# A change to a kernel

A Trainium2 kernel in raw Bass. Each change is traced through the code before it is run; then its result is given, and at the end why.

## The inputs

From the reference program:

~~~python
kernel_name = 'mk_decoder_postln_d2_seqx_r8_7ba2c5'
~~~

The reference program's inputs, by name, type and shape:

~~~text
x: float32 [4, 256, 128]
ctx_512: float32 [4, 1601, 64]
L0_attn_Wq: float32 [128, 128]
L0_attn_bq: float32 [128]
L0_attn_Wk: float32 [128, 128]
L0_attn_bk: float32 [128]
L0_attn_Wv: float32 [128, 128]
L0_attn_bv: float32 [128]
L0_attn_Wo: float32 [128, 128]
L0_attn_bo: float32 [128]
L0_xattn_Wk: float32 [128, 128]
L0_xattn_bk: float32 [128]
L0_xattn_Wq: float32 [128, 128]
L0_xattn_bq: float32 [128]
L0_xattn_Wv: float32 [128, 128]
L0_xattn_bv: float32 [128]
L0_xattn_Wck: float32 [64, 128]
L0_xattn_bck: float32 [128]
L0_xattn_Wcq: float32 [128, 128]
L0_xattn_bcq: float32 [128]
L0_xattn_Wcv: float32 [64, 128]
L0_xattn_bcv: float32 [128]
L0_xattn_Wp: float32 [128, 128]
L0_xattn_bp: float32 [128]
L0_ffn_Wg: float32 [8, 128]
L0_ffn_W1: float32 [8, 256, 128]
L0_ffn_b1: float32 [8, 256]
L0_ffn_W2: float32 [8, 256, 128]
L0_ffn_b2: float32 [8, 256]
L0_ffn_W3: float32 [8, 128, 256]
L0_ffn_b3: float32 [8, 128]
L1_attn_w_in: float32 [128, 256]
L1_attn_b_in: float32 [256]
L1_attn_w_gx: float32 [8, 32, 16]
L1_attn_b_gx: float32 [128]
L1_attn_w_ga: float32 [8, 32, 16]
L1_attn_b_ga: float32 [128]
L1_attn_a_real_param: float32 [128]
L1_attn_a_imag_param: float32 [128]
L1_attn_w_out: float32 [256, 128]
L1_attn_b_out: float32 [128]
L1_xattn_Wq: float32 [128, 128]
L1_xattn_bq: float32 [128]
L1_xattn_Wk: float32 [64, 128]
L1_xattn_bk: float32 [128]
L1_xattn_Wv: float32 [64, 128]
L1_xattn_bv: float32 [128]
L1_ffn_w1_w: float32 [512, 128]
L1_ffn_w1_s: float32 [512]
L1_ffn_w2_w: float32 [512, 128]
L1_ffn_w2_s: float32 [512]
L1_ffn_h1_w: float32 [512, 512]
L1_ffn_h1_s: float32 [512]
L1_ffn_h2_w: float32 [512, 512]
L1_ffn_h2_s: float32 [512]
L1_ffn_w3_w: float32 [128, 512]
L1_ffn_w3_s: float32 [128]
~~~

## The kernel

This version passes the check below. Parts that the changes do not touch are left out, as marked.

~~~python
from contextlib import ExitStack
import numpy as np
import concourse.bass as bass
from concourse import mybir
ALU = mybir.AluOpType
ACT = mybir.ActivationFunctionType
AX = mybir.AxisListType
F32 = mybir.dt.float32
BF16 = mybir.dt.bfloat16
F32R = mybir.dt.float32r
U32 = mybir.dt.uint32
NB, TQ, C = 4, 256, 128
T = NB * TQ
H, HD = 16, 8
TK, CC = 1601, 64
NKT = (TK + 127) // 128
KLAST = TK - 128 * (NKT - 1)
NG = H // 4
NU = NB * NG
NST = NKT + 2
ROWS = 6 * HD
KROWS = ROWS + 2
GROUP = 64
VW = HD + 1
E, DFF = 8, 256
HID = 512
CH = 512
NCH = T // CH
# ... lines 29 to 32 left out
SLOTS = 4
# ... lines 34 to 37 left out
EXP_LN = "natural_log_exp_and_others"
# ... lines 39 to 42 left out
    at, views = 0, []
# ... lines 44 to 57 left out
def decoder_program(nc, a, out):
    persistent = ExitStack()
    with persistent:
# ... lines 61 to 65 left out
        def sems(stack, *names):
            made = [sem_owner[0].enter_context(nc.semaphore(n)) for n in names]
            if sem_owner[0] is first_sems:
                first_named.extend(made)
            return made
        X = keep("X", [C, T])
        R = keep("R", [C, T])
        base = keep("base", [128, a["base"].shape[1]])
        mean_out, averager, ident, biases = columns_of(base, [C, C, 128, len(BIAS_COLUMNS)])
        ctx_t = keep("ctx_t", [128, NB, TK])
        col = {n: biases[:, i:i + 1] for i, n in enumerate(BIAS_COLUMNS)}
        kc_scr = nc.dram_tensor("kc_scr", [3, NB, 128, TK], BF16).ap()
        xs_scr = {n: nc.dram_tensor(f"{n}_scr", [NB, 6, 128, TQ], BF16).ap() for n in ("ks", "qs", "qc")}
        exp_scr = nc.dram_tensor("exp_scr", [E, 2, 128, 3 * DFF], F32).ap()
        comb_scr = nc.dram_tensor("comb_scr", [E, T], F32).ap()
        def ln_parts(stack, tag, psum_c, psum_v, r_ready, apart=False, buffers=None):
            sq, lnv, rstd = buffers or [stack.enter_context(nc.sbuf_tensor(f"{tag}_{n}", [C, T], F32)) for n in ("sq", "ln", "rstd")]
# ... lines 83 to 115 left out
        def slot(name, shape, dt):
            return slots_scope.enter_context(nc.sbuf_tensor(name, shape, dt))
        kc = [slot(f"kc{s}", [128, 2, TK], BF16) for s in range(SLOTS)]
        ks = [slot(f"ks{s}", [128, 2, TQ], BF16) for s in range(SLOTS)]
        qq = [slot(f"qq{s}", [128, 2, 2, TQ], BF16) for s in range(SLOTS)]
        masks_b = slot("masks_b", [128, 3, 2, 128], BF16)
# ... lines 122 to 124 left out
        def held(scope, name, shape, dt=F32):
            return scope.enter_context(nc.sbuf_tensor(name, shape, dt))
# ... lines 127 to 135 left out
        with ExitStack() as first_scope:
            att_w = held(first_scope, "att_w", [128, a["att_w"].shape[1]])
            qt, kt, qsq, ksq = (held(first_scope, n, [C, T]) for n in ("qt", "kt", "qsq", "ksq"))
            ksum = held(first_scope, "ksum", [128, 8])
            v0 = held(first_scope, "v0", [128, 8, C + 1])
            e1 = held(first_scope, "e1", [128, 2, 2 * TQ])
            p0 = held(first_scope, "p0", [128, NB, 2 * TQ])
            rden = held(first_scope, "rden", [128, 8])
            masks_f = held(first_scope, "masks_f", [128, 3, 2, 128])
            ln1_buffers = [held(first_scope, f"ln1_{n}", [C, T]) for n in ("ln", "rstd")]
        o_all = held(outputs_scope, "o_all", [128, NU, 2 * TQ])
        with ExitStack() as st:
            prob = held(st, "prob", [128, P_RING, 4, TQ])
            with ExitStack() as parts_scope:
                proj_w = held(parts_scope, "proj_w", [128, a["proj_w"].shape[1]])
                hi, mid, low = (held(parts_scope, n, [C, 2, TK], BF16) for n in ("hi", "mid", "low"))
# ... lines 152 to 155 left out
            vst = held(st, "vst", [128, NB, NG, NKT, 4 * VW])
            vss = held(st, "vss", [128, NB, NG, 2, 4 * VW])
# ... lines 158 to 160 left out
            ps = st.enter_context(nc.psum_tensor("ps1", [128, 8, 512], F32))
            s1 = ps[:, 4:8, :].rearrange("p (n e) k -> p n e k", e=2)
            s2 = ps[:, 0:S2_RING, :]
            o_ps = ps[:, S2_RING, :]
            wq0, wk0, wv0, wo0, bv0, half_neg, neg_col = columns_of(att_w, [C] * 6 + [1])
# ... lines 166 to 183 stand in the diff
            X_KINDS = ("qc", "qs", "ks")
            x_out = {n: sems(st, *[f"{n}_out{b}" for b in range(NB)]) for n in X_KINDS}
            SLOT_INC, SELF_INC, MAX_INC = 16 * 8, 16 * 4, 16 * 4
            (den_in, den_done, s1_ready, s1_read, pm_done, nm_ready, m1_done, mrow_ready, s2_ready, exp_done, av_done,
             o_zero, o_copied) = sems(st, "den_in", "den_done", "s1_ready", "s1_read", "pm_done", "nm_ready",
# ... lines 189 to 195 stand in the diff
            for gi, (kind, n) in enumerate(groups):
# ... lines 197 to 204 stand in the diff
                if kind == "kc":
                    return [buf[:, n % 2, c0:c0 + w] for buf in (hi, mid, low)]
                if kind == "ks":
                    return [xk[:, part, c0:c0 + w] for part in range(3)]
                return [xq[:, part, ("qc", "qs").index(kind), c0:c0 + w] for part in (1, 2, 0)]
# ... lines 210 to 220 stand in the diff
                else:
                    engine.wait_ge(v_act, n - DVE_VALUES + 1)
            by_chunk = ps[:, 4:8, :].rearrange("p (c k) n -> p c k n", k=2)
            pe_ln, pe_ln2, act_ln, act_ln2, dve_ln, x_ready = ln_parts(st, "ln1", by_chunk[:, :, 0], by_chunk[:, :, 1], g_r,
                                                                       buffers=(qsq, *ln1_buffers))
            s1_order = []
            for m in range(NU):
# ... lines 228 to 242 left out
            def head_rows(e, rows=ROWS):
                return slice(GROUP * e, GROUP * e + rows)
# ... lines 245 to 257 stand in the diff
                            at, row = GROUP * e, 32 * g + 16 * e
                            for part, r0, copies in ((0, 0, 3), (1, 3, 2), (2, 5, 1)):
                                src = kc_scr[part, b, row:row + 16, :].rearrange("(c j) t -> c (j t)", j=2)
                                sp.dma_start(kc[s][at + HD * r0:at + HD * (r0 + copies)],
                                             src.unsqueeze(0).to_broadcast([copies, HD, 2 * TK])).then_inc(slot_in[s], 16)
                    def split_out(kind, b):
                        j = last_piece[groups.index((kind, b // 2))]
                        sp.wait_ge(j_hi, j + 1)
                        sp.wait_ge(j_mid, j + 1)
                        sp.wait_ge(*lows(j))
                        q = slice(b * TQ, (b + 1) * TQ)
# ... lines 269 to 276 left out
                    def load_split(kind, m):
                        s, b, g = m % SLOTS, m // NG, m % NG
                        if g == 0:
                            sp.wait_ge(x_out[kind][b], 16 * 3)
                        for e in range(2):
                            at, row = GROUP * e, 32 * g + 16 * e
                            dst = ks[s][at:at + ROWS] if kind == "ks" else qq[s][at:at + ROWS, ("qc", "qs").index(kind)]
                            src = xs_scr[kind][b, :, row:row + 16, :].rearrange("r (c j) t -> r c (j t)", j=2)
                            sp.dma_start(dst, src).then_inc(slot_in[s] if kind == "qc" else self_in[s], 16)
                    def max_rows(m):
                        s = m % SLOTS
                        sp.wait_ge(mrow_ready, m + 1)
                        for e in range(2):
                            for part in range(2):
# ... lines 291 to 327 stand in the diff
                            if m:
                                sp.wait_ge(av_done, NST * m)
                            load_context(n)
                            for kind in X_KINDS:
                                load_split(kind, n)
                    sp.wait_ge(o_copied, NU - 1)
                    sp.dma_start(den[:, 0, :], o_all[HD:128:32, 0:NU - 1, :]).then_inc(den_in, 16)
                    sp.wait_ge(den_done, 5)
                    for part in range(3):
                        sp.dma_start(rden_rows[4 * part:4 * part + 4, 0:NU - 1, :], den_part[:, part, :]).then_inc(rden_in, 16)
# ... lines 338 to 359 stand in the diff
                    for s in range(2):
                        pool.wait_ge(j_out[s], 16 * 6)
                    for e in range(E):
                        r = e % 2
                        if e >= 2:
                            pool.wait_ge(parts_left[r], 32 * (e // 2))
                        pool.dma_start(raw[r][:], a["wexp"][e, :, 0:3 * DFF]).then_inc(raw_in, 16)
# ... lines 367 to 371 left out
                        for part, src in enumerate((raw_high[r], raw_low[r])):
                            pool.dma_start(exp_scr[e, part], src[:].bitcast(F32)).then_inc(parts_left[r], 16)
# ... lines 374 to 377 left out
                def _(pe):
                    def keys(j):
                        gi, c0, w = pieces[j]
                        kind, n = groups[gi]
                        if j >= 2:
                            pe.wait_ge(j_rem, j - 1)
                        if kind == "kc":
                            pe.wait_ge(ld_ctx[n], 16)
                            pe.matmul(ps[:, j % 2, 0:w], wck, ctx_t[:, n, c0:c0 + w], start=True, stop=True).then_inc(j_ps, 1)
                        else:
                            pe.wait_ge(x_ready, n + 1)
                            pe.matmul(ps[:, j % 2, 0:w], wx[kind], X[:, c0:c0 + w], start=True, stop=True).then_inc(j_ps, 1)
                    def values(n):
# ... lines 391 to 396 left out
                        for i in range(count):
                            if t0 is None:
                                last = pe.matmul(ps[:, 2 + n % 2, i * w:(i + 1) * w],
                                                 X[:, (2 * b + i) * 128:(2 * b + i + 1) * 128], wv_x, start=True, stop=True)
# ... lines 401 to 403 left out
                                last = pe.matmul(ps[0:k, 2 + n % 2, i * w:(i + 1) * w],
                                                 ctx_t[:, b, t * 128:t * 128 + k], wcv, start=True, stop=True)
# ... lines 406 to 411 stand in the diff
                                      start=True, stop=False)
                            last = pe.matmul(o, half_neg, qsq[:, q], start=False, stop=True)
# ... lines 414 to 419 stand in the diff
                                                 p0[:, b, t * TQ + i * 128:t * TQ + (i + 1) * 128], v0[:, 2 * b + t, :],
                                                 start=(t == 0), stop=(t == 1))
                        last.then_inc(g_o, 1)
                    def turn(c):
                        pe.wait_ge(g_otok, 2 * c + 2)
                        for i in range(4):
                            last = pe.transpose(ps[:, 4 + 2 * c, i * 128:(i + 1) * 128], o_tok[:, 4 * c + i, :], ident)
                        last.then_inc(g_t, 1)
                    def project(c):
# ... lines 429 to 493 stand in the diff
                            done = pe.matmul(o, ident_b[rows, half, :], mask[rows, half, :].unsqueeze(1).to_broadcast([64, 2, 128]),
                                             start=False, stop=(half == 1), skip_group_check=True)
                        return done
                    def score_part(m, i, e):
# ... lines 498 to 500 left out
                        if i < 12:
                            jt, c = i // 3, i % 3
                            j, t = jt // 2, jt % 2
                            return pe.matmul(bank, qq[s][rows, 0, j, t * 128:(t + 1) * 128], kc[s][rows, j, c * 512:(c + 1) * 512],
# ... lines 505 to 549 left out
                    def outputs(n, t):
# ... lines 551 to 570 left out
                    def scores_and_half(g, h):
# ... lines 572 to 587 left out
                        if h == NU * HALVES:
                            turn_maxima(NU - 1)
# ... lines 590 to 624 stand in the diff
                        act.wait_ge(j_ps, j + 1)
                        wait_parts_left(act, j)
                        if kind == "kc":
                            act.activation(parts_of(j)[0], ps[:, j % 2, 0:w], ACT.Copy).then_inc(j_hi, 1)
                        else:
                            act.activation(parts_of(j)[0], ps[:, j % 2, 0:w], ACT.Identity,
                                           bias=col[x_bias[kind]]).then_inc(j_hi, 1)
                    def middle(j):
                        act.wait_ge(j_rem, j + 1)
                        act.activation(parts_of(j)[1], rem[:, j % 2, 0:pieces[j][2]], ACT.Copy).then_inc(j_mid, 1)
                    def values(n):
                        act.wait_ge(v_ps, n + 1)
                        b, t0, count = values_order[n]
                        k = 128 if t0 + count < NKT else KLAST
# ... lines 639 to 644 stand in the diff
                                           ACT.Exp, bias=ksum[:, 2 * b + t:2 * b + t + 1], scale=2.0).then_inc(g_e1, 1)
                        act.wait_ge(g_e1, 2 * (b + 1))
                        act.activation(p0[:, b, :], e1[:, b % 2, :], ACT.Exp).then_inc(g_p, 1)
# ... lines 648 to 688 stand in the diff
                    for g in range(NU * NST):
                        n, t = g // NST, g % NST
# ... lines 691 to 693 left out
                        for e in range(2):
                            k = 2 * g + e
                            if e == 0 and g >= P_RING:
                                act.wait_ge(av_done, g - P_RING + 1)
                            act.wait_ge(s2_ready, k + 1)
# ... lines 699 to 716 stand in the diff
                        dve.wait_ge(j_hi, j + 1)
                        if j >= 2:
                            dve.wait_ge(j_mid, j - 1)
                            dve.wait_ge(*lows(j - 2))
                        high = parts_of(j)[0]
                        if kind == "kc":
                            dve.tensor_tensor(rem[:, j % 2, 0:w], ps[:, j % 2, 0:w], high, ALU.subtract).then_inc(j_rem, 1)
                        else:
                            dve.scalar_tensor_tensor(out=rem[:, j % 2, 0:w], in0=ps[:, j % 2, 0:w], scalar=col[x_bias[kind]],
                                                     in1=high, op0=ALU.add, op1=ALU.subtract).then_inc(j_rem, 1)
                    def low_part(j):
                        dve.wait_ge(j_mid, j + 1)
                        dve.tensor_tensor(parts_of(j)[2], rem[:, j % 2, 0:pieces[j][2]], parts_of(j)[1],
                                          ALU.subtract).then_inc(x_low, 1)
                    def values(n):
                        dve.wait_ge(v_ps, n + 1)
                        if values_order[n][0] == "x":
                            b = values_order[n][1]
                            dve.tensor_tensor(vss[:, b], ps[:, 2 + n % 2, 0:2 * H * VW].rearrange(
                                "p (t g n) -> p g t n", t=2, g=NG), bv_x.rearrange("p (g n) -> p g n", g=NG).unsqueeze(
                                    2).to_broadcast([128, NG, 2, 4 * VW]), ALU.add).then_inc(v_sb, 1)
                            return
                        b, t0, count = values_order[n]
                        k = 128 if t0 + count < NKT else KLAST
                        dve.tensor_copy(vst[0:k, b, :, t0:t0 + count, :], ps[0:k, 2 + n % 2, 0:count * H * VW].rearrange(
                            "p (t g n) -> p g t n", t=count, g=NG)).then_inc(v_sb, 1)
                    def divide(b):
                        o = ps[:, 4 + b, 0:2 * (C + 1)].rearrange("p (i n) -> p i n", i=2)
                        dve.wait_ge(g_o, b + 1)
                        dve.reciprocal(rden[:, 2 * b:2 * b + 2].unsqueeze(2), o[:, :, C:C + 1]).then_inc(g_rden, 1)
                        dve.wait_ge(g_rden, b + 1)
                        dve.tensor_tensor(o_tok[:, 2 * b:2 * b + 2, :], o[:, :, 0:C],
                                          rden[:, 2 * b:2 * b + 2].unsqueeze(2).to_broadcast([128, 2, C]),
                                          ALU.mult).then_inc(g_otok, 1)
                    def residual(c):
                        dve.wait_ge(g_wo, c + 1)
# ... lines 753 to 795 stand in the diff
                        banks = s1[:, n % 2, :, :]
                        if i < 12:
                            jt, c = i // 3, i % 3
                            dve.tensor_reduce(pm[:, m % 2, c, :, jt], banks, AX.X, ALU.max).then_inc(s1_read, 1)
                        elif i == 12:
                            dve.tensor_reduce(pm[:, m % 2, 3, :, :], banks[:, :, 0:4 * KLAST].rearrange("p e (i n) -> p e i n", i=4),
                                              AX.X, ALU.max).then_inc(s1_read, 1)
# ... lines 803 to 819 left out
                    for m in range(NU):
                        for i in range(HALVES):
# ... lines 822 to 829 stand in the diff
                            dve.memset(o_ps, 0.0).then_inc(o_zero, 1)
                    row(NU - 1)
                    dve.wait_ge(den_in, 16)
                    reciprocals(dve, den, den_part, den_done)
        def right(name, shape, dt=F32):
            return persistent.enter_context(nc.sbuf_tensor(name, shape, dt, side="right"))
        up_w = [[right(f"up_{part}{s}", [128, 2 * DFF], F32R) for part in ("high", "low")] for s in range(2)]
        down_w = [[right(f"down_{part}{s}", [128, DFF], F32R) for part in ("high", "low")] for s in range(2)]
        exp_bias = [right(f"exp_bias{s}", [128, 2 * (DFF // 128)]) for s in range(2)]
        up_in, down_in = ([persistent.enter_context(nc.semaphore(f"{n}_in{s}")) for s in range(2)] for n in ("up", "down"))
# ... lines 840 to 842 left out
def emit_rest(nc, a, out, keep, sems, first_sems, first_named, ln_parts, X, R, ctx_t, col, o_all, scopes, later, rden_rows, rden_in, experts, b3,
# ... lines 844 to 846 left out
    def load_up(sp, e, s):
        for part in range(2):
            src = parts_of_all[part, bass.ds(e, 1), :, 0:2 * DFF].rearrange("o p n -> (o p) n")
            sp.dma_start(up_w[s][part][:].bitcast(F32), src).then_inc(up_in[s], 16)
        sp.dma_start(exp_bias[s][:], a["wexp"][bass.ds(e, 1), :, 3 * DFF:].rearrange("o p n -> (o p) n")).then_inc(up_in[s], 16)
    def load_down(sp, e, s):
        for part in range(2):
            src = parts_of_all[part, bass.ds(e, 1), :, 2 * DFF:].rearrange("o p n -> (o p) n")
            sp.dma_start(down_w[s][part][:].bitcast(F32), src).then_inc(down_in[s], 16)
    with ExitStack() as st:
        def sb(name, shape, dt=F32):
            return st.enter_context(nc.sbuf_tensor(name, shape, dt))
# ... lines 859 to 874 left out
        ps = st.enter_context(nc.psum_tensor("ps3", [128, 8, 512], F32))
# ... lines 876 to 878 left out
        pe_ln, pe_ln2, act_ln, act_ln2, dve_ln, x_ready = ln_parts(st, "ln2", ps[:, 4:6, :], ps[:, 6:8, :], r_ready)
# ... lines 880 to 997 left out
    with ExitStack() as st:
        def sb(name, shape, dt=F32):
            return st.enter_context(nc.sbuf_tensor(name, shape, dt))
# ... lines 1001 to 1007 left out
        hh = [sb(f"hh_{part}", [128, 4, CH], F32R) for part in ("high", "low")]
        xa = [sb(f"x4_{part}", [C, T], F32R) for part in ("high", "low")]
        ps = st.enter_context(nc.psum_tensor("ps4", [128, 8, 512], F32))
# ... lines 1011 to 1013 left out
        pe_ln, pe_ln2, act_ln, act_ln2, dve_ln, x_ready = ln_parts(st, "ln3", ps[:, 0:2, :], ps[:, 2:4, :], r_ready)
# ... lines 1015 to 1150 left out
                        def low_part(k):
                            dve.wait_ge(high_done, n + (s * NT + k + 1))
                            dve.tensor_tensor(hh[1][:, k, :], whole[:, k, :], hh[0][:, k, :],
                                              ALU.subtract).then_inc(h_done, 1)
# ... lines 1155 to 1165 left out
    with ExitStack() as st:
        def sb(name, shape, dt=F32):
            return st.enter_context(nc.sbuf_tensor(name, shape, dt))
# ... lines 1169 to 1172 left out
        v.update(t5=v["thi"], t6=v["tlo"], sq=v["ga"], carry=carry)
# ... lines 1174 to 1176 left out
        ps = st.enter_context(nc.psum_tensor("ps5", [128, 8, 512], F32))
# ... lines 1178 to 1180 left out
        pe_ln, pe_ln2, act_ln, act_ln2, dve_ln, x_ready = ln_parts(st, "ln4", ps[:, 0:2, :], ps[:, 2:4, :], r_ready)
# ... lines 1182 to 1334 left out
    with ExitStack() as st:
        def sb(name, shape, dt=F32):
            return st.enter_context(nc.sbuf_tensor(name, shape, dt))
# ... lines 1338 to 1344 left out
        qk_high, qk_low = (sb(f"qk_{part}", [2 * CC, T], F32R) for part in ("high", "low"))
# ... lines 1346 to 1352 left out
        rden = sb("rden6", [C, 2, TQ])
        att = sb("att6", [C, 2, TQ])
        s1 = st.enter_context(nc.psum_tensor("s1_6", [128, 4, 512], F32))
# ... lines 1356 to 1362 left out
        pe_ln, pe_ln2, act_ln, act_ln2, dve_ln, x_ready = ln_parts(st, "ln5", s1[:, 0:2, :], s1[:, 2:4, :], r_ready)
# ... lines 1364 to 1431 left out
                def outputs(b, p):
                    k = b * PAIRS + p
                    pe.wait_ge(exp_done, k + 1)
                    for t in range(2 * p, min(2 * p + 2, NKT)):
                        m = 128 if t < NKT - 1 else KLAST
                        last = pe.matmul(o_ps[0:CC + 1, 0:TQ], ctx_k[0:m, b, t, :], prob[0:m, k % 3, t % 2, :],
                                         start=(t == 0), stop=(t == NKT - 1))
                    last.then_inc(av_done, 1)
# ... lines 1440 to 1544 left out
    with ExitStack() as st:
        def sb(name, shape, dt=F32):
            return st.enter_context(nc.sbuf_tensor(name, shape, dt))
        NM = HID // 128
        xa = [sb(f"x7_{n}", [C, T], F32R) for n in ("high", "low")]
# ... lines 1550 to 1553 left out
        place += [[sb(f"h_{part}{n}", [128, NM, CH], F32R) for part in ("high", "low")] for n in (1, 2)]
# ... lines 1555 to 1557 left out
        ps = st.enter_context(nc.psum_tensor("ps7", [128, 8, 512], F32))
# ... lines 1559 to 1561 left out
        pe_ln, pe_ln2, act_ln, _, dve_ln, x_ready, act_log, act_exp = ln_parts(
            st, "ln6", ps[:, 2:4, :], ps[:, 4:6, :], r_ready, apart=True)
# ... lines 1564 to 1677 left out
BIAS_COLUMNS = ("bq0", "bk0", "bo0", "bks", "bqs", "bqc", "bp", "eps", "a_real", "one", "b_in0", "b_in1", "bgx", "bga",
# ... lines 1679 to 1701 left out
        bias = value_columns(f[name][None])
# ... lines 1703 to 1757 left out
    for n, src in (("s1", "w1_s"), ("s2", "w2_s"), ("sh1", "h1_s"), ("sh2", "h2_s")):
# ... lines 1759 to 1774 left out
~~~

## The check

Each version is built for the chip and then run in the instruction-level simulator with its race detector on. The run must end, and the outputs must be finite and agree with the reference within bounds. A version can fail by a data race, a semaphore race, a deadlock, NaN or inf, wrong values, a read of memory that it has not written, or a refusal by the build. The simulator fills memory that was never written with NaN and refuses most reads of bytes that still belong to an earlier tile.

## Change 1, to the kernel above

~~~diff
--- before.py
+++ after.py
@@ -166,18 +166,19 @@
             wck, wx_ks, wx_qs, wx_qc, wcv, wv_x, bv_x = columns_of(proj_w, [C] * 4 + [H * VW] * 3)
             o_tok = qt[:].rearrange("p (t n) -> p t n", t=8)
             o_chan = kt
-            (ld_att, ld_base, ld_proj, ld_x, ones_set, filled, masks_cast) = sems(
-                st, "ld_att", "ld_base", "ld_proj", "ld_x", "ones_set", "filled", "masks_cast")
+            (ld_qk, ld_att, ld_bias, ld_base, ld_proj, ones_set, filled, masks_cast) = sems(
+                st, "ld_qk", "ld_att", "ld_bias", "ld_base", "ld_proj", "ones_set", "filled", "masks_cast")
+            ld_x = sems(st, "ld_x0", "ld_x1")
             ld_masks, later_in, raw_in, *parts_left = (persistent.enter_context(nc.semaphore(n)) for n in (
                 "ld_masks", "later_in", "raw_in", "parts_left0", "parts_left1"))
+            j_out = [persistent.enter_context(nc.semaphore(n)) for n in ("j_out0", "j_out1")]
             ld_ctx = sems(st, *[f"ld_ctx{b}" for b in range(NB)])
-            (g_qk, g_qk_sb, g_sq, g_ksum, g_ksum_sb, g_v, g_v_sb, g_s, g_e1, g_p, g_o, g_rden, g_otok, g_t, g_ochan,
+            (g_qk, g_qk_sb, g_ksq, g_qsq, g_ksum, g_ksum_sb, g_v, g_v_sb, g_s, g_e1, g_p, g_o, g_rden, g_otok, g_t, g_ochan,
              g_wo, g_r) = sems(st, *[f"g_{n}" for n in (
-                 "qk", "qk_sb", "sq", "ksum", "ksum_sb", "v", "v_sb", "s", "e1", "p", "o", "rden", "otok", "t", "ochan",
+                 "qk", "qk_sb", "ksq", "qsq", "ksum", "ksum_sb", "v", "v_sb", "s", "e1", "p", "o", "rden", "otok", "t", "ochan",
                  "wo", "r")])
             (j_ps, j_hi, j_rem, j_mid, c_low, x_low, v_ps, v_sb, v_act) = sems(
                 st, "j_ps", "j_hi", "j_rem", "j_mid", "c_low", "x_low", "v_ps", "v_sb", "v_act")
-            j_out = sems(st, "j_out0", "j_out1")
             slot_in = sems(st, *[f"slot_in{s}" for s in range(SLOTS)])
             self_in = sems(st, *[f"self_in{s}" for s in range(SLOTS)])
             max_in = sems(st, *[f"max_in{s}" for s in range(SLOTS)])
@@ -189,7 +190,7 @@
                                                "m1_done", "mrow_ready", "s2_ready", "exp_done", "av_done", "o_zero", "o_copied")
             rden_in = persistent.enter_context(nc.semaphore("rden_in"))
             (raw_split,) = sems(st, "raw_split")
-            groups = [("kc", 0), ("kc", 1), ("qc", 0), ("qs", 0), ("ks", 0), ("qc", 1), ("qs", 1), ("ks", 1), ("kc", 2), ("kc", 3)]
+            groups = [("kc", 0), ("qc", 0), ("qs", 0), ("ks", 0), ("qc", 1), ("qs", 1), ("ks", 1), ("kc", 1), ("kc", 2), ("kc", 3)]
             wx = {"ks": wx_ks, "qs": wx_qs, "qc": wx_qc}
             x_bias = {"ks": "bks", "qs": "bqs", "qc": "bqc"}
             pieces = []
@@ -197,8 +198,7 @@
                 pieces += [(gi, c0, min(512, TK - c0)) for c0 in range(0, TK, 512)] if kind == "kc" else [(gi, n * CH, CH)]
             last_piece = [max(j for j, p in enumerate(pieces) if p[0] == gi) for gi in range(len(groups))]
             is_ctx = [groups[p[0]][0] == "kc" for p in pieces]
-            X_PIECES = [j for j in range(len(pieces)) if not is_ctx[j]]
-            LATE = X_PIECES[-1] + 1
+            FIRST_X, SECOND_X, SECOND_KEYS, LATE_KEYS = 4, 7, 10, 14
             def parts_of(j):
                 gi, c0, w = pieces[j]
                 kind, n = groups[gi]
@@ -210,11 +210,14 @@
             def wait_parts_left(engine, j):
                 if is_ctx[j] and groups[pieces[j][0]][1] >= 2:
                     engine.wait_ge(j_out[groups[pieces[j][0]][1] % 2], 16 * 3)
+            def low_on_dve(j):
+                return FIRST_X <= j < SECOND_X
             def lows(j):
-                return (c_low if is_ctx[j] else x_low), sum(is_ctx[i] == is_ctx[j] for i in range(j + 1))
+                return (x_low if low_on_dve(j) else c_low), sum(low_on_dve(i) == low_on_dve(j) for i in range(j + 1))
             ctx_values = {b: [(b, t0, min(3, NKT - t0)) for t0 in range(0, NKT, 3)] for b in range(NB)}
-            values_order = [*ctx_values[0], *ctx_values[1], *[("x", b) for b in range(NB)], *ctx_values[2], *ctx_values[3]]
+            values_order = [*ctx_values[0], *[("x", b) for b in range(NB)], *ctx_values[1], *ctx_values[2], *ctx_values[3]]
             DVE_VALUES = 1 + max(n for n, v in enumerate(values_order) if v[0] == "x")
+            LATE_VALUES = DVE_VALUES + 3
             def wait_values_out(engine, n):
                 if n < DVE_VALUES:
                     engine.wait_ge(v_sb, n + 1)
@@ -245,13 +248,6 @@
             with nc.Block() as block:
                 @block.sync
                 def _(sp):
-                    def parts_out(b):
-                        j = last_piece[groups.index(("kc", b))]
-                        sp.wait_ge(j_hi, j + 1)
-                        sp.wait_ge(j_mid, j + 1)
-                        sp.wait_ge(*lows(j))
-                        for part, src in enumerate((hi, mid, low)):
-                            sp.dma_start(kc_scr[part, b], src[:, b % 2, :]).then_inc(j_out[b % 2], 16)
                     def load_context(m):
                         s, b, g = m % SLOTS, m // NG, m % NG
                         for e in range(2):
@@ -291,37 +287,31 @@
                                 at = GROUP * e + ROWS + part
                                 sp.dma_start(qq[s][at:at + 1, :, :, :].rearrange("o k j (t q) -> o (k j t) q", t=2),
                                              mrow[s][8 * e:8 * e + 8, part, :]).then_inc(max_in[s], 16)
-                    sp.dma_start(X[:], a["x_t"]).then_inc(ld_x, 16)
-                    sp.dma_start(att_w[:], a["att_w"]).then_inc(ld_att, 16)
-                    sp.dma_start(base[:], a["base"]).then_inc(ld_base, 16)
-                    parts_out(0)
+                    for c in range(NCH):
+                        at = slice(c * CH, (c + 1) * CH)
+                        sp.dma_start(X[:, at], a["x_t"][:, at]).then_inc(ld_x[c], 16)
+                    sp.dma_start(biases, a["base"][:, 3 * C:]).then_inc(ld_bias, 16)
+                    sp.dma_start(att_w[:, 2 * C:], a["att_w"][:, 2 * C:]).then_inc(ld_att, 16)
+                    sp.dma_start(base[:, 0:3 * C], a["base"][:, 0:3 * C]).then_inc(ld_base, 16)
                     sp.wait_ge(filled, 2 * SLOTS)
                     sp.wait_ge(j_out[0], 16 * 3)
                     load_context(0)
-                    load_context(1)
-                    parts_out(1)
                     split_out("qc", 0)
                     split_out("qs", 0)
                     load_split("qc", 0)
                     split_out("ks", 0)
                     load_split("qs", 0)
                     load_split("ks", 0)
-                    for kind in X_KINDS:
-                        load_split(kind, 1)
-                    parts_out(2)
-                    for kind in X_KINDS:
-                        split_out(kind, 1)
-                    load_context(2)
-                    for kind in X_KINDS:
-                        load_split(kind, 2)
+                    for m in (1, 2):
+                        load_context(m)
+                        for kind in X_KINDS:
+                            load_split(kind, m)
                     for m in range(NU):
                         max_rows(m)
                         n = m + SLOTS - 1
-                        if m == 0:
-                            parts_out(3)
-                            for b in range(2, NB):
-                                for kind in X_KINDS:
-                                    split_out(kind, b)
+                        if m < 3:
+                            for kind in X_KINDS:
+                                split_out(kind, m + 1)
                         if n < NU:
                             if n % NG == 0:
                                 sp.wait_ge(j_out[n // NG % 2], 16 * 3 * (n // NG // 2 + 1))
@@ -338,22 +328,32 @@
                     sp.wait_ge(rden_in, 48)
                 @block.gpsimd
                 def _(pool):
-                    pool.dma_start(masks_f[:], a["masks"]).then_inc(ld_masks, 16)
                     for s in range(SLOTS):
                         pool.memset(kc[s][:], 1.0).then_inc(filled, 1)
                         pool.memset(ks[s][:], 1.0).then_inc(filled, 1)
+                    pool.dma_start(masks_f[:], a["masks"]).then_inc(ld_masks, 16)
                     pool.wait_ge(filled, 2 * SLOTS)
-                    pool.wait_ge(ld_masks, 16)
-                    pool.tensor_copy(masks_b[:], masks_f[:]).then_inc(masks_cast, 1)
-                    pool.wait_ge(masks_cast, 1)
                     def low_part(j):
                         wait_parts_left(pool, j)
                         pool.wait_ge(j_mid, j + 1)
                         pool.tensor_tensor(parts_of(j)[2], rem[:, j % 2, 0:pieces[j][2]], parts_of(j)[1],
                                            ALU.subtract).then_inc(c_low, 1)
+                    def parts_out(b):
+                        j = last_piece[groups.index(("kc", b))]
+                        pool.wait_ge(j_hi, j + 1)
+                        pool.wait_ge(j_mid, j + 1)
+                        pool.wait_ge(*lows(j))
+                        for part, src in enumerate((hi, mid, low)):
+                            pool.dma_start(kc_scr[part, b], src[:, b % 2, :]).then_inc(j_out[b % 2], 16)
                     for j in range(len(pieces)):
-                        if is_ctx[j]:
+                        if not low_on_dve(j):
                             low_part(j)
+                        if j == last_piece[0]:
+                            pool.wait_ge(ld_masks, 16)
+                            pool.tensor_copy(masks_b[:], masks_f[:]).then_inc(masks_cast, 1)
+                            pool.wait_ge(masks_cast, 1)
+                        if j in last_piece and is_ctx[j]:
+                            parts_out(groups[pieces[j][0]][1])
                     pool.dma_start(b3[:], a["b3"]).then_inc(later_in, 16)
                     for n in FOR_BLOCK_3:
                         pool.dma_start(later[n][:], a[n]).then_inc(later_in, 16)
@@ -406,6 +406,7 @@
                         last.then_inc(v_ps, 1)
                     def scores(b):
                         q = slice(b * TQ, (b + 1) * TQ)
+                        pe.wait_ge(g_qsq, b // 2 + 1)
                         for t in range(2):
                             o = ps[:, 4 + b, t * TQ:(t + 1) * TQ]
                             pe.matmul(o, kt[:, b * TQ + t * 128:b * TQ + (t + 1) * 128], qt[:, q],
@@ -414,6 +415,7 @@
                         last.then_inc(g_s, 1)
                     def attend(b):
                         pe.wait_ge(g_p, b + 1)
+                        pe.wait_ge(g_v_sb, b // 2 + 1)
                         for i in range(2):
                             for t in range(2):
                                 last = pe.matmul(ps[:, 4 + b, i * (C + 1):(i + 1) * (C + 1)],
@@ -429,65 +431,65 @@
                         pe.wait_ge(g_ochan, c + 1)
                         pe.matmul(ps[:, 5 + 2 * c, :], wo0, o_chan[:, c * CH:(c + 1) * CH],
                                   start=True, stop=True).then_inc(g_wo, 1)
-                    pe.wait_ge(ld_x, 16)
+                    def own_values(c):
+                        for t in range(4 * c, 4 * c + 4):
+                            last = pe.matmul(ps[:, 2 + c, (t % 4) * C:(t % 4 + 1) * C],
+                                             X[:, t * 128:(t + 1) * 128], wv0, start=True, stop=True)
+                        last.then_inc(g_v, 1)
+                    def key_norms(c):
+                        pe.wait_ge(g_ksq, c + 1)
+                        for t in range(4 * c, 4 * c + 4):
+                            last = pe.matmul(ps[:, c, t:t + 1], ksq[:, t * 128:(t + 1) * 128], neg_col, start=True, stop=True)
+                        last.then_inc(g_ksum, 1)
+                    pe.wait_ge(ld_qk, 16)
+                    for c in range(NCH):
+                        pe.wait_ge(ld_x[c], 16)
+                        for i, w in enumerate((wq0, wk0)):
+                            pe.matmul(ps[:, 4 + 2 * c + i, :], w, X[:, c * CH:(c + 1) * CH],
+                                      start=True, stop=True).then_inc(g_qk, 1)
                     pe.wait_ge(ld_att, 16)
-                    for i, w in enumerate((wq0, wk0)):
-                        for c in range(NCH):
-                            pe.matmul(ps[:, 4 + 2 * i + c, :], w, X[:, c * CH:(c + 1) * CH],
-                                      start=True, stop=True).then_inc(g_qk, 1)
-                    for t in range(8):
-                        last = pe.matmul(ps[:, 2 + t // 4, (t % 4) * C:(t % 4 + 1) * C],
-                                         X[:, t * 128:(t + 1) * 128], wv0, start=True, stop=True)
-                        if t % 4 == 3:
-                            last.then_inc(g_v, 1)
+                    own_values(0)
+                    key_norms(0)
+                    scores(0)
+                    own_values(1)
+                    scores(1)
+                    key_norms(1)
                     pe.wait_ge(ld_proj, 16)
                     pe.wait_ge(ones_set, 1)
+                    pe.wait_ge(g_ksum_sb, 2)
                     keys(0)
+                    attend(0)
+                    scores(2)
+                    attend(1)
+                    scores(3)
                     keys(1)
-                    pe.wait_ge(g_v_sb, 2)
-                    pe.wait_ge(g_sq, 4)
-                    for t in range(8):
-                        last = pe.matmul(ps[:, 3, t:t + 1], ksq[:, t * 128:(t + 1) * 128], neg_col, start=True, stop=True)
-                    last.then_inc(g_ksum, 1)
-                    scores(0)
-                    values(0)
-                    pe.wait_ge(g_ksum_sb, 1)
-                    for b in range(1, NB):
-                        scores(b)
-                        values(b)
-                    keys(2)
-                    attend(0)
-                    keys(3)
-                    attend(1)
-                    values(4)
-                    attend(2)
-                    attend(3)
                     pe.wait_ge(ld_base, 16)
                     turn(0)
-                    values(5)
+                    attend(2)
+                    project(0)
+                    attend(3)
+                    pe_ln(0)
+                    keys(2)
                     turn(1)
+                    pe_ln2(0)
+                    project(1)
+                    keys(3)
+                    pe_ln(1)
+                    values(0)
+                    pe_ln2(1)
                     keys(4)
-                    project(0)
-                    values(6)
-                    project(1)
                     keys(5)
-                    pe_ln(0)
-                    values(7)
-                    pe_ln(1)
-                    keys(6)
-                    pe_ln2(0)
-                    values(8)
-                    pe_ln2(1)
-                    keys(7)
-                    keys(8)
+                    values(1)
+                    for i in range(3):
+                        keys(6 + i)
+                        values(2 + i)
                     keys(9)
-                    values(9)
-                    keys(10)
-                    keys(11)
                     for i in range(4):
-                        values(10 + i)
-                        if i < 2:
-                            keys(12 + i)
+                        values(5 + i)
+                    for i in range(4):
+                        keys(SECOND_KEYS + i)
+                        if i < 3:
+                            values(DVE_VALUES + i)
                     def add_mask(o, mask, e):
                         rows = slice(GROUP * e, GROUP * (e + 1))
                         for half in range(2):
@@ -590,35 +592,33 @@
                     pe.wait_ge(masks_cast, 1)
                     for h in range(HALVES + S1_LEAD):
                         half(h)
-                        if LATE + h < len(pieces):
-                            keys(LATE + h)
-                        if DVE_VALUES + h < len(values_order):
-                            values(DVE_VALUES + h)
+                        if LATE_KEYS + h < len(pieces):
+                            keys(LATE_KEYS + h)
+                        if LATE_VALUES + h < len(values_order):
+                            values(LATE_VALUES + h)
                     pe.wait_ge(j_rem, len(pieces))
                     for n in (DVE_VALUES - 1, len(values_order) - 1):
                         wait_values_out(pe, n)
                     for g in range(NU * NST):
                         scores_and_half(g, g + HALVES + S1_LEAD)
-                        if g:
-                            outputs((g - 1) // NST, (g - 1) % NST)
-                    outputs(NU - 1, NST - 1)
+                        if g >= 2:
+                            outputs((g - 2) // NST, (g - 2) % NST)
+                    for t in (NST - 2, NST - 1):
+                        outputs(NU - 1, t)
                 @block.scalar
                 def _(act):
+                    act.dma_start(att_w[:, 0:2 * C], a["att_w"][:, 0:2 * C]).then_inc(ld_qk, 16)
+                    act.preload_act_table_set(EXP_LN)
+                    act.wait_ge(ld_x[1], 16)
                     act.dma_start(proj_w[:], a["proj_w"]).then_inc(ld_proj, 16)
                     for b in range(NB):
                         act.dma_start(ctx_t[0:CC, b, :], a["ctx_t"][:, b, :]).then_inc(ld_ctx[b], 16)
-                    act.preload_act_table_set(EXP_LN)
-                    act.wait_ge(ld_base, 16)
-                    for i in range(4):
-                        act.wait_ge(g_qk, i + 1)
-                        dst, c = (qt, kt)[i // 2], i % 2
-                        act.activation(dst[:, c * CH:(c + 1) * CH], ps[:, 4 + i, :], ACT.Identity,
-                                       bias=col[("bq0", "bk0")[i // 2]]).then_inc(g_qk_sb, 1)
-                    for i in (2, 3, 0, 1):
-                        act.wait_ge(g_qk_sb, i + 1)
-                        src, dst, c = (qt, kt)[i // 2], (qsq, ksq)[i // 2], i % 2
-                        act.activation(dst[:, c * CH:(c + 1) * CH], src[:, c * CH:(c + 1) * CH],
-                                       ACT.Square).then_inc(g_sq, 1)
+                    act.wait_ge(ld_bias, 16)
+                    for c in range(NCH):
+                        for i, (dst, bias) in enumerate(((qt, "bq0"), (kt, "bk0"))):
+                            act.wait_ge(g_qk, 2 * c + i + 1)
+                            act.activation(dst[:, c * CH:(c + 1) * CH], ps[:, 4 + 2 * c + i, :], ACT.Identity,
+                                           bias=col[bias]).then_inc(g_qk_sb, 1)
                     def high(j):
                         gi, c0, w = pieces[j]
                         kind, b = groups[gi]
@@ -639,6 +639,7 @@
                         act.activation(vst[0:k, b, :, t0:t0 + count, :], ps[0:k, 2 + n % 2, 0:count * H * VW].rearrange(
                             "p (t g n) -> p g t n", t=count, g=NG), ACT.Copy).then_inc(v_act, 1)
                     def numerators(b):
+                        act.wait_ge(g_ksum_sb, b // 2 + 1)
                         act.wait_ge(g_s, b + 1)
                         for t in range(2):
                             act.activation(e1[:, b % 2, t * TQ:(t + 1) * TQ], ps[:, 4 + b, t * TQ:(t + 1) * TQ],
@@ -648,41 +649,39 @@
                     def turned(c):
                         act.wait_ge(g_t, c + 1)
                         act.activation(o_chan[:, c * CH:(c + 1) * CH], ps[:, 4 + 2 * c, :], ACT.Copy).then_inc(g_ochan, 1)
+                    numerators(0)
+                    numerators(1)
                     high(0)
+                    numerators(2)
+                    middle(0)
+                    numerators(3)
                     high(1)
-                    act.wait_ge(g_ksum_sb, 1)
-                    numerators(0)
-                    middle(0)
-                    numerators(1)
+                    turned(0)
                     middle(1)
-                    numerators(2)
-                    numerators(3)
+                    act_ln(0)
                     high(2)
+                    turned(1)
                     middle(2)
+                    act_ln2(0)
                     high(3)
+                    act_ln(1)
                     middle(3)
-                    turned(0)
-                    turned(1)
+                    act_ln2(1)
                     high(4)
-                    middle(4)
-                    act_ln(0)
-                    high(5)
-                    act_ln(1)
-                    middle(5)
-                    act_ln2(0)
-                    high(6)
-                    act_ln2(1)
-                    middle(6)
-                    high(7)
-                    for j in range(8, LATE):
+                    for j in range(5, SECOND_KEYS):
                         middle(j - 1)
                         high(j)
-                    for i in range(len(values_order) - DVE_VALUES):
-                        if LATE + i <= len(pieces):
-                            middle(LATE + i - 1)
-                        if LATE + i < len(pieces):
-                            high(LATE + i)
-                        values(DVE_VALUES + i)
+                    for i in range(4):
+                        middle(SECOND_KEYS + i - 1)
+                        high(SECOND_KEYS + i)
+                        if i < 3:
+                            values(DVE_VALUES + i)
+                    for i in range(len(values_order) - LATE_VALUES):
+                        if LATE_KEYS + i <= len(pieces):
+                            middle(LATE_KEYS + i - 1)
+                        if LATE_KEYS + i < len(pieces):
+                            high(LATE_KEYS + i)
+                        values(LATE_VALUES + i)
                     def copy_out(n):
                         act.wait_ge(av_done, NST * (n + 1))
                         act.activation(o_all[:, n, :], o_ps, ACT.Copy).then_inc(o_copied, 1)
@@ -699,18 +698,25 @@
                             act.activation(prob[0:p, g % P_RING, 2 * e:2 * e + 2, q0:TQ],
                                            s2[0:p, k % S2_RING, 0:2 * w].rearrange("p (i q) -> p i q", i=2),
                                            ACT.Exp, scale=SCALE).then_inc(exp_done, 1)
-                            if t == 1 and e == 0 and n:
+                            if t == 1 and e == 1 and n:
                                 copy_out(n - 1)
                     copy_out(NU - 1)
                 @block.vector
                 def _(dve):
                     dve.memset(ctx_t[CC:128], 1.0).then_inc(ones_set, 1)
                     dve.memset(v0[:, :, C:C + 1], 1.0)
-                    dve.wait_ge(ld_att, 16)
-                    for i in range(2):
-                        dve.wait_ge(g_v, i + 1)
-                        dve.tensor_tensor(v0[:, 4 * i:4 * i + 4, 0:C], ps[:, 2 + i, :].rearrange("p (t n) -> p t n", t=4),
+                    def squares(c):
+                        at = slice(c * CH, (c + 1) * CH)
+                        dve.wait_ge(g_qk_sb, 2 * c + 2)
+                        dve.tensor_tensor(ksq[:, at], kt[:, at], kt[:, at], ALU.mult).then_inc(g_ksq, 1)
+                        dve.tensor_tensor(qsq[:, at], qt[:, at], qt[:, at], ALU.mult).then_inc(g_qsq, 1)
+                    def own_values(c):
+                        dve.wait_ge(g_v, c + 1)
+                        dve.tensor_tensor(v0[:, 4 * c:4 * c + 4, 0:C], ps[:, 2 + c, :].rearrange("p (t n) -> p t n", t=4),
                                           bv0.unsqueeze(1).to_broadcast([128, 4, C]), ALU.add).then_inc(g_v_sb, 1)
+                    def key_norms(c):
+                        dve.wait_ge(g_ksum, c + 1)
+                        dve.tensor_copy(ksum[:, 4 * c:4 * c + 4], ps[:, c, 4 * c:4 * c + 4]).then_inc(g_ksum_sb, 1)
                     def rest(j):
                         gi, c0, w = pieces[j]
                         kind, b = groups[gi]
@@ -753,43 +759,42 @@
                         dve.scalar_tensor_tensor(out=R[:, c * CH:(c + 1) * CH], in0=ps[:, 5 + 2 * c, :],
                                                  scalar=col["bo0"], in1=X[:, c * CH:(c + 1) * CH],
                                                  op0=ALU.add, op1=ALU.add).then_inc(g_r, 1)
+                    dve.wait_ge(ld_att, 16)
+                    squares(0)
+                    own_values(0)
+                    key_norms(0)
+                    squares(1)
+                    own_values(1)
+                    key_norms(1)
+                    divide(0)
                     rest(0)
+                    divide(1)
                     rest(1)
-                    dve.wait_ge(g_ksum, 1)
-                    dve.tensor_copy(ksum[:], ps[:, 3, 0:8]).then_inc(g_ksum_sb, 1)
-                    for n in range(4):
-                        values(n)
-                    divide(0)
+                    divide(2)
+                    residual(0)
+                    divide(3)
                     rest(2)
-                    divide(1)
+                    residual(1)
+                    dve_ln(0)
                     rest(3)
-                    values(4)
-                    divide(2)
-                    divide(3)
-                    values(5)
-                    residual(0)
+                    values(0)
+                    dve_ln(1)
                     rest(4)
-                    values(6)
-                    residual(1)
                     rest(5)
-                    values(7)
+                    low_part(4)
+                    values(1)
                     rest(6)
-                    dve_ln(0)
-                    values(8)
-                    dve_ln(1)
-                    rest(7)
-                    rest(8)
-                    values(9)
+                    low_part(5)
+                    values(2)
+                    low_part(6)
+                    for i in range(2):
+                        rest(7 + i)
+                        values(3 + i)
                     rest(9)
-                    low_part(8)
-                    rest(10)
-                    low_part(9)
-                    for i in range(3):
-                        rest(11 + i)
-                        low_part(10 + i)
-                        values(10 + i)
-                    low_part(13)
-                    values(13)
+                    for i in range(4):
+                        values(5 + i)
+                    for i in range(4):
+                        rest(SECOND_KEYS + i)
                     def reduce_half(m, i):
                         n = s1_at[m, i]
                         dve.wait_ge(s1_ready, n + 1)
@@ -822,8 +827,8 @@
                             reduce_half(m, i)
                             if m and i == 0:
                                 row(m - 1)
-                            if m == 0 and LATE + i < len(pieces):
-                                rest(LATE + i)
+                            if m == 0 and LATE_KEYS + i < len(pieces):
+                                rest(LATE_KEYS + i)
                         combine(m)
                         if m == 0:
                             dve.wait_ge(v_act, len(values_order) - DVE_VALUES)
~~~

### Trace

1. Hunks in order.
 - Semaphores: `ld_qk`, `ld_bias`, two `ld_x`; `g_sq` becomes `g_ksq`/`g_qsq`; `j_out` becomes persistent.
 - `groups` reordered, with constants 4, 7, 10, 14 in place of `LATE`; `lows` split by engine; `values_order` puts x second; `LATE_VALUES` is new.
 - SP: `parts_out` removed, input loads split, `split_out`/`load_split` reordered.
 - Pool: masks load moved, `parts_out` added, low parts of x pieces 7-9 added.
 - PE: per-chunk projections, banks 4+2c+i; key norms in banks 0 and 1; new order; `outputs` lags by two.
 - ACT: `att_w` load, squares removed, new order, `copy_out` at e == 1.
 - DVE: `squares`, `own_values`, `key_norms`, new order.

2. Piece numbering. TK = 1601 gives four pieces per kc group (0, 512, 1024, 1536). So kc0 = 0-3, qc0/qs0/ks0 = 4-6, qc1/qs1/ks1 = 7-9, kc1 = 10-13, kc2 = 14-17, kc3 = 18-21. The constants 4, 7, 10, 14 match. Values: NKT = 13 gives five entries per b; kc0 is 0-4, x 5-8, then 9-23. `DVE_VALUES` = 9, `LATE_VALUES` = 12. ACT emits 9, 10, 11, then 12 to 23; middles 9-12, then 13-21; highs 10-13, then 14-21. None is missed or doubled. The PE loop must reach h = 11; the `i == 12` branch implies HALVES of at least 13.

3. Inputs. Who writes each moved operand? `wq0`, `wk0` are columns 0:2C, by the ACT load, and PE waits `ld_qk`. The rest of `att_w` (wv0, wo0, bv0, half_neg, neg_col) has `ld_att`, waited on PE and DVE. The `biases` view starts at 3C = 384 of `base`; ACT waits `ld_bias`, and DVE learns it through `g_qk_sb`. `ident` and the averagers have `ld_base`, waited before `turn(0)`. X has `ld_x[c]` per chunk. The loads are to disjoint bytes.

4. Does a new bank use overlap an old reader? Chunk 0 q/k fill banks 4, 5; chunk 1 fills 6, 7. `scores(b)` waits `g_qsq` at b//2+1; `squares(c)` waits `g_qk_sb` at 2c+2, so ACT has read both banks. Key norms use banks 0 and 1, columns 4c:4c+4, and DVE copies the same columns; `pe.wait_ge(g_ksum_sb, 2)` stands before `keys(0)`. `own_values` uses banks 2, 3; `values(0)` follows `attend(3)`, which waits `g_v_sb` 2. `attend(b)` overwrites bank 4+b after `g_p` b+1. `turn(0)` writes bank 4 after `g_otok` 2, and `project(0)` bank 5 after the same. These uses are ordered.

5. Aliases. `o_tok` is `qt`: `divide(b)` writes columns b*256 on, which only `scores(b)` and `squares` read, both finished before `g_o` b+1. `o_chan` is `kt`: `turned(0)` writes 0:512 after scores 0 and 1; `turned(1)` after scores 2 and 3. LN's `sq` is `qsq`; all four scores precede `pe_ln(0)` on PE. `e1[:, b % 2]` is reused by `numerators(2)`: it waits `g_s` 3, from `scores(2)`, which is issued after `attend(0)` waited `g_p` 1. `numerators(3)` is likewise covered by `attend(1)`. Sound.

6. Can the opening deadlock? PE: key_norms(0) needs `squares(0)`, DVE's first work. DVE key_norms(0) gets `g_ksum` 1. PE scores(0), own_values(1), scores(1) follow, and key_norms(1) needs squares(1), next on DVE. keys(0); attend(0) needs numerators(0), met. DVE divide(0), rest(0); ACT high(0), numerators(2) after PE scores(2), middle(0) after rest(0). attend(1), scores(3), keys(1); DVE divide(1) lets turn(0) go, ACT turned(0) lets project(0) go after attend(2). DVE divide(2), residual(0); pe_ln(0) needs chunk 0's residual. divide(3) needs attend(3), issued earlier. turn(1) follows; ACT high(2) gets keys(2). project(1), residual(1) after rest(2), pe_ln(1). No cycle.

7. LN order is now ln(0), ln2(0), ln(1), ln2(1). The bodies of `ln_parts` are left out; per-chunk waits would fit, and nothing printed shows a shared counter.

8. Middle pieces. rest(4) needs `j_mid` 3 and `c_low` 3. rest(6) needs lows(4) = `x_low` 1, by DVE low_part(4) just before. low_part(6) needs middle(6), which ACT issues after rest(6) and before high(7). rest(7) needs `x_low` 2, rest(8) `x_low` 3. rest(9) needs lows(7): pieces 0-3 and 7, `c_low` 5, by Pool. Each low writer uses one semaphore in rising order, so a wait has one meaning. DVE values(3) follows rest(7), and PE issues it after keys(7); values(4) follows rest(8) and keys(8), which needs `j_rem` 7. keys(9) comes after values(4), which wants earlier value copies. Consistent.

9. Pool. `parts_out(0)` follows low_part(3) and waits `j_hi` 4, `j_mid` 4, `c_low` 4, so the three sources are complete. A plain copy from the Pool queue is legal per the Trainium skill's DMA page. Operands of the new x subtraction are all SBUF, so Pool's lack of PSUM access does not bite. Mask copy waits `ld_masks`. kc2 reuses half 0 only after `j_out[0]` 48; that semaphore cannot reach 96 early, since kc2's stores depend on that wait. Pool's later wait of 96 per semaphore equals two groups of three.

10. SP. load_context(0) waits `j_out[0]` 48; units 1 and 2 are also b = 0. split_out of b = 1 occurs at m = 0, before load_split(·, 4) at m = 1, where `j_out[1]` 48 is waited. b = 2 is stored at m = 1, read at m = 5; b = 3 at m = 2, read at m = 9. At n = 8 the wait is 96 on `j_out[0]`. Every load has a prior producer.

11. Does the lag of two close a ring against itself? Before scores(g), outputs through g-3 are done, so `av_done` = g-2. scores(g) needs at most the exps of g-1, which need `av_done` g-P_RING. That holds for P_RING of 2 or more; its value is left out. At a unit boundary g = n*NST+1, PE performs scores(g), then outputs of n*NST-1, giving `av_done` n*NST. ACT's `copy_out(n-1)` after t = 1, e = 1 waits exactly that. outputs(n, 0) comes in iteration n*NST+2, after scores needing only exps already issued before the copy. The copy precedes the next group's overwrite, provided the omitted body keeps its `o_copied` wait. The closing loop issues the last two.

12. Late bank handover: DVE waits `v_act` 15 before zeroing `o_ps`; PE waits `v_sb` 9 and `v_act` 15, plus `j_rem` 22, before the second scores. Counts match 24 values. s1's banks 4-7 follow LN through `x_ready` 2 in keys(7).

13. Forecast: a pass. The riskiest new access is `divide` overwriting `qt` while later scores are still unissued; the per-b column ranges, with `g_o`, close it. Residual risk lies in the unseen LN bodies and P_RING.

Verdict before the run: it passes the check (chance of passing: 80 in 100).

### Result

The version failed with a data race.

~~~text
RaceCondition: Single-core race (core 0)
WRITE(raw0) without proper synchronization with prior op READ(proj_w) which is PE instruction #172, but this WRITE is only synchronized with PE instructions through #154. The current op is SDMA packets on SWDGE queue 0 (qPoolDynamic) engines 0,1,2,3,4,5,6,7,8,9,10,11,12,13,14,15 (#18 on engine 0).
Prior Instruction I-903 :  PE Matmult wait:S[ld_ctx3]>=16 out=[dt.float32@ps1_set+1536:[[4096, 65], [1, 144]]] in=[dt.float32@proj_w_set+512:[[944, 128], [1, 144]], dt.float32@ctx_t_set+6339:[[6404, 128], [1, 65]]] start_tensor_calc=True stop_tensor_calc=True tile_size=(128, 128) tile_position=(0, 0)  update:S[v_ps]++1
Current Instruction I-529 :  PL DMACopy wait:S[j_out1]>=96 out=[dt.float32@raw0_set:[[768, 128], [1, 768]]] in=[dt.float32@in_wexp_set:[[772, 128], [1, 768]]] queue=qPoolDynamic mode=Copy oob_is_err=True cce_op=AluOpType.bypass single_packet=False ant_dge_precooked=False  update:S[raw_in]+=16
~~~

## Trying a fix

The message sets Pool's write of `raw0`, waiting `j_out1` at 96, against PE #172, which reads `proj_w` in the same bytes. Pool knows PE only through #154. #172 has 65 rows and waits `ld_ctx3`: the last `values` entry, 23, issued at h = 11. The last keys, piece 21, go out at h = 7, so `j_out` cannot cover it. Before, SP issued `parts_out(3)` after `max_rows(0)` had waited `mrow_ready` 1; moving `parts_out` to Pool lost that order. Unit 0's maxima need half 12, which PE issues after values(23). Pool must therefore wait for `mrow_ready` 1 before its first raw load. `v_ps` 24 would cover this read, but `mrow_ready` also restores the other orderings that SP carried. Both raw buffers are loaded after this point.

~~~diff
--- before.py
+++ after.py
@@ -358,4 +358,5 @@
                     for n in FOR_BLOCK_3:
                         pool.dma_start(later[n][:], a[n]).then_inc(later_in, 16)
+                    pool.wait_ge(mrow_ready, 1)
                     for s in range(2):
                         pool.wait_ge(j_out[s], 16 * 6)
~~~

With the wait, the raw loads come after unit 0's maxima and so after every `values` matmul; `j_out` at 96 still covers the stores from `hi`, `mid` and `low`. All low parts and stores precede the wait on Pool, so the first maxima need nothing behind it, and no cycle is visible. Later increments of `mrow_ready` follow the counted one. The body of `row`, likely the writer of that semaphore, is left out, and a later overlap may still show. Chance of passing: 80 in 100.

The patched version passed the check.

The run confirms that one added wait removes the race; it does not show that the other orderings SP carried were needed, and the patched version was not run on a chip. "Pool must therefore wait for `mrow_ready` 1" is too strong: `v_ps` 24 covers this read, as the try says. That `mrow_ready` "also restores the other orderings that SP carried" is too broad: the patch puts one wait before the raw loads, and the stores of the last group still do not wait for `mrow_ready`. The cure orders more than the named read needs: the raw loads again wait for unit 0's maxima, as they did through `j_out[1]` before the change. The bodies tying `mrow_ready` to those maxima are left out.

## Why change 1 failed

The rule is in the code and the message: a count of finished stores orders a later write behind those stores and what is ordered before them, not behind other readers of the memory that the write takes over. Before the change, SP's `mrow_ready` wait in `max_rows(0)` supplied that order. By the Trainium skill's architecture page, engines run in parallel and synchronize only through semaphores, so on a chip weights could be overwritten in use (not run).

The trace in hindsight. Step 9 went wrong. It checked "Pool's later wait of 96 per semaphore equals two groups of three" as a count and never asked what that wait protects. It weighed the moved stores by their sources, their legality and the reuse of the stored buffers only. The wait stands before `pool.dma_start(raw[r][:], ...)`, and `proj_w` shares `parts_scope` with `hi`, `mid` and `low`, the buffers whose stores it counts. That suggests the whole scope is being given up.

The removed `if m == 0:` with `parts_out(3)`, behind `max_rows(m)`, shows an order that left with the move. Step 2 had the numbers, and setting the offsets `LATE_KEYS + h` and `LATE_VALUES + h` side by side shows value matmuls outlasting the key pieces. Step 12 followed the end of the values to DVE and PE, but not to Pool. Step 13 named another access as riskiest, and its pass forecast was false.

To carry over. When a store moves to another engine, list the waits that stood before it in its old place, and for each later wait on its semaphore check every reader of the memory released, weights as well as the stored buffers.
